# Modulated transformer block with rotary attention and top-8-of-64 expert routing

A Trainium2 kernel in raw Bass, and a series of changes to it. Each change is traced through the code, then its result is given.

The kernel normalises, modulates and attends over four batches of 512 tokens, then routes each token to eight of 64 experts and adds a shared expert. TensorE does the matmuls and transposes, ScalarE the activations and many of the moves out of PSUM, and VectorE the statistics, routing, residual sums and other moves out of PSUM. Pool scatters pair numbers (token times eight plus choice) into a DRAM slot table, which SP reads back into tbl. Expert tiles then run in rounds of eight: Pool gathers rows into eight xg slots up to AHEAD tiles in front and scatters the results from four yb buffers. Every engine runs its own stream, and order between engines comes from counted semaphores, as does that between dependent VectorE instructions.

## The inputs

The reference program's inputs, by name, type and shape:

~~~text
L0_attn_X: float32 [4, 512, 512]
L0_attn_W_in: float32 [1536, 512]
L0_attn_b_in: float32 [1536]
L0_attn_W_out: float32 [512, 512]
L0_attn_b_out: float32 [512]
L0_ffn_gate_w: float32 [64, 512]
L0_ffn_gu_w: float32 [64, 256, 512]
L0_ffn_dp_w: float32 [64, 512, 128]
L0_ffn_sh_gate_w: float32 [128, 512]
L0_ffn_sh_up_w: float32 [128, 512]
L0_ffn_sh_down_w: float32 [512, 128]
L0_ffn_sh_gate1_w: float32 [1, 512]
L0_c: float32 [4, 512]
L0_wmod: float32 [512, 3072]
~~~

## The kernel

This version passes the check below. Parts that the changes do not touch are left out, as marked.

~~~python
from contextlib import ExitStack
import numpy as np
import concourse.bass as bass
from concourse import mybir
ALU = mybir.AluOpType
ACT = mybir.ActivationFunctionType
F32 = mybir.dt.float32
BF16 = mybir.dt.bfloat16
I32 = mybir.dt.int32
U32 = mybir.dt.uint32
P = 128
BATCH = 4
SEQ = 512
D = 512
KC = D // P
TPB = SEQ // P
TOKENS = BATCH * SEQ
TILES = TOKENS // P
ROT = D // 2
HALF = ROT // 2
EXPERTS = 64
TOPK = 8
INNER = 128
EV = EXPERTS + 1
GU = 2 * INNER
WROW = KC * GU + D
WSLOTS = 4
SLOT_COLS = TOKENS // P
PAIRS = TOKENS * TOPK
XW = D + EXPERTS
EXPERT_TILES = TOKENS * TOPK // P + EXPERTS
PLAN = EXPERT_TILES + 8
ROUND = 8
AHEAD = 7
YBUFS = 4
ROUNDS = EXPERT_TILES // ROUND
assert AHEAD <= ROUND == PLAN - EXPERT_TILES
DUMMY_COL = EV * SLOT_COLS
BACK = 5
EARLY = 2
LATE = TOPK - EARLY
BY_PE = 4
NMOD = 6
LN_EPS = 1e-5
NEG = -3.0e38
ROOT_GUESS = 1.8348545e-20
C_ID, C_TRI, C_TRI65, C_FLAT = 0, 128, 256, 256 + EV
CONSTS = C_FLAT + PLAN
class Tally:
    def __init__(self, sem, start=0):
        self.sem, self.start, self.n = sem, start, 0
# ... lines 52 to 55 left out
def build(nc, x_in, w_in, b_col, b_row, w_out, b_out, gates, experts, c_t, w_mod, tables, rope_rows,
          rope_cols, out):
    slots = nc.dram_tensor("slot_table", [P * EXPERTS * SLOT_COLS, 1], I32)
    h2_rows = nc.dram_tensor("h2_rows", [TOKENS, XW], F32)
    y_rows = nc.dram_tensor("y_rows", [PAIRS, D], F32)
    h2t_kept = nc.dram_tensor("h2t_kept", [P, KC * SEQ], F32)
    mod_rows = nc.dram_tensor("mod_rows", [BATCH, NMOD * D], F32)
    ctx = ExitStack()
    with ctx:
        def sb(name, shape, dt=F32):
            return ctx.enter_context(nc.sbuf_tensor(name, shape, dt))
        def sem(name):
            return ctx.enter_context(nc.semaphore(name))
        x = sb("x", [P, TILES * D])
        front = sb("front", [P, KC * NMOD * D])
        region = [front[:, i * KC * D:(i + 1) * KC * D] for i in range(NMOD)]
# ... lines 72 to 103 left out
        tbl = sb("tbl", [P, DUMMY_COL + 1], I32)
        pair = sb("pair", [P, TILES, TOPK], I32)
        first_row = sb("first_row", [P, EXPERTS], I32)
        bqc = sb("bqc", [P, KC])
# ... lines 108 to 111 left out
        stats = sb("stats", [P, TPB, 6])
        mean_var = sb("mean_var", [P, TILES, 2])
        rstd = sb("rstd", [P, TILES])
        shift = sb("shift", [P, TILES])
        std = sb("std", [P, TILES])
        stats2 = sb("stats2", [P, TPB, 6])
        mean_var2 = sb("mean_var2", [P, TPB, 2])
# ... lines 119 to 125 left out
        logit = sb("logit", [P, TPB, EV])
        topv = sb("topv", [P, TPB, TOPK])
        ntop = sb("ntop", [P, TPB])
        replaced = sb("replaced", [P, TPB, EXPERTS])
# ... lines 130 to 136 left out
        sh1 = sb("sh1", [P, TPB])
        gate_sh = sb("gate_sh", [P, TILES])
        rank_i = sb("rank_i", [P, TPB, EXPERTS], I32)
        rank_c = sb("rank_c", [P, TPB, EXPERTS], I32)
        key = sb("key", [P, TPB, EXPERTS])
        ktop = sb("ktop", [P, TILES, TOPK])
        spot = sb("spot", [P, TPB, TOPK], I32)
        spot_p = sb("spot_p", [P, TPB, TOPK], I32)
        spot_c = sb("spot_c", [P, TPB, TOPK], I32)
        place = [sb(f"place{i}", [P, TPB, TOPK], I32) for i in range(2)]
        arow = region[5][0:1, 0:D]
        count_f = sb("count_f", [EV, 1])
# ... lines 149 to 166 left out
        back_at = [((0, 1, 2), (9, 10, 11)), ((3, 4, 5), (12, 13, 14)), ((6, 7, 8), (23, 24, 25)),
                   ((16, 17, 18), (26, 27, 28)), ((20, 21, 22), (29, 30, 31))]
        back_half = [[(wqkv if h[0] >= 20 else front)[:, (h[0] % 20) * D:(h[0] % 20 + LATE // 2) * D]
                      .rearrange("p (k d) -> p k d", k=LATE // 2) for h in halves] for halves in back_at]
        back = [[half[:, k, :] for half in halves for k in range(LATE // 2)] for halves in back_half]
        early = ([wo[:, i, :] for i in range(4)] + [xn[:, i, :] for i in range(4)] + [h2[:, i, :] for i in range(4)]
                 + [rows_a[:, i, :] for i in range(3)] + [rows_b[:, i, :] for i in range(2)] + [bias_kv[:, i, :] for i in range(2)]
                 + [r[:, 2 * i:2 * i + 2, :].rearrange("p a c -> p (a c)") for r in (kcos, ksin) for i in range(2)]
                 + [qcos[:, :], qsin[:, :], shared_act[:, :], shared_inter[:, :]]
                 + [shared_w[:, i * D:(i + 1) * D] for i in range(3)] + [region[5][:, i * D:(i + 1) * D] for i in (2, 3)])
        early = [early[k * TILES:(k + 1) * TILES] for k in range(EARLY)]
        assert all(len(e) == TILES for e in early)
        modr = [h2[0:BATCH, 0:3, :], h2T[0:BATCH, 0:3, :]]
        bout_r = h2[0:BATCH, 3, :]
        first = [h2T[0:BATCH, 3, :], shared_inter[0:BATCH, :]]
        mod_t = [shared_w[0:BATCH, i * D:(i + 1) * D] for i in range(3)]
        bank = [ctx.enter_context(nc.psum_tensor(f"bank{i}", [P, 512], F32)) for i in range(8)]
        mod_bank = [bank[m][0:BATCH, :] for m in (0, 1, 4, 6, 7, 0)]
        s_const = sem("s_const")
        s_cT = sem("s_cT")
        s_small = sem("s_small")
        s_wmod_part = [sem(f"s_wmod0_{k}") for k in range(KC)]
        s_wmod = [sem(f"s_wmod{i}") for i in range(NMOD)]
        s_x0 = sem("s_x0")
        s_x1 = sem("s_x1")
        s_xrest = sem("s_xrest")
        s_win = [sem("s_win_q"), sem("s_win_k"), sem("s_win_v")]
        s_att = sem("s_att")
        s_late = sem("s_late")
        s_modw = sem("s_modw")
        s_rows_a = sem("s_rows_a")
        s_rows_b = sem("s_rows_b")
        s_rows_g = sem("s_rows_g")
        s_prefill = sem("s_prefill")
        s_h2w = sem("s_h2w")
        s_kept = sem("s_kept")
        s_again = sem("s_again")
        s_scat = [sem("s_scat0"), sem("s_scat1")]
        s_tbl = [sem(f"s_tbl{i}") for i in range(4)]
        s_fill = sem("s_fill")
        s_silu = sem("s_silu")
        s_mod = sem("s_mod")
        s_modv = sem("s_modv")
        s_modT = sem("s_modT")
        s_modr = sem("s_modr")
        s_first = sem("s_first")
        s_cst = sem("s_cst")
        s_v = sem("s_v")
        s_vl = sem("s_vl")
        s_va = sem("s_va")
        s_vb = sem("s_vb")
        s_vq = sem("s_vq")
        s_vc = sem("s_vc")
        s_vd = sem("s_vd")
        s_mv = sem("s_mv")
        s_xn = sem("s_xn")
        s_pres = sem("s_pres")
        s_res = sem("s_res")
        s_tpA = sem("s_tpA")
# ... lines 226 to 273 left out
        s_xg = [sem(f"s_xg{i}") for i in range(ROUND)]
        s_gid = sem("s_gid")
        s_sid = sem("s_sid")
        s_wgt = sem("s_wgt")
# ... lines 278 to 287 left out
        s_fl = [[sem(f"s_fl{i}a"), sem(f"s_fl{i}b")] for i in range(BACK)]
        s_early = [sem(f"s_early{k}") for k in range(EARLY)]
        s_esum = sem("s_esum")
        s_ft = sem("s_ft")
        s_fm = sem("s_fm")
# ... lines 293 to 295 left out
        out_view = out.rearrange("(g p) d -> p g d", p=P)
        x_tiles = x[:, :].rearrange("p (g d) -> p g d", g=TILES)
        h2_view = h2_rows[:, 0:D].rearrange("(b i p) d -> b p i d", i=TPB, p=P)
        w_view = h2_rows[:, D:XW].rearrange("(b i p) e -> b p i e", i=TPB, p=P)
        y_view = y_rows[:, :].rearrange("(g p k) d -> g p k d", p=P, k=TOPK)
        def x_at(g):
            return x[:, bass.ds(g * D, D)]
        def mod_row(m, b):
            return mod_rows[b, m * D:(m + 1) * D].unsqueeze(0).to_broadcast([P, D])
        def apart(eng):
            eng.nop(nofuse=True)
        FIRST_TURN = (3, 5, 6, 7)
        LAST = BATCH - 1
        KEPT, HELD = 1, 2
        h2T_of = {0: h2T, KEPT: hT, HELD: h2T, LAST: xn}
        gate_banks = {0: 2, KEPT: 2, HELD: 4, LAST: 0}
        down_banks = {0: (2, 3, 2, 3), KEPT: (2, 3, 6, 7), HELD: (4, 5, 2, 3), LAST: (0, 1, 6, 7)}
        act_of = {0: shared_act[:, :], KEPT: shared_act[:, :], HELD: kv[:, 0, :], LAST: kv[:, 1, :]}
        inter_of = {0: shared_inter[:, :], KEPT: shared_inter[:, :], HELD: kv[:, 2, :], LAST: kv[:, 3, :]}
        HT = TPB // 2
        def finish_h2(eng, b, tiles=range(TPB)):
            eng.wait_ge(s_rows_b, 32 * (b + 1))
            eng.wait_ge(s_tpC, KC * (b + 1))
            for i in tiles:
                eng.tensor_tensor(h2[:, i, :], h2[:, i, :], rows_b[:, 0, :], ALU.mult).then_inc(s_h2m, 1)
                eng.wait_ge(s_h2m, TPB * b + i + 1)
                eng.tensor_tensor(h2[:, i, :], h2[:, i, :], rows_b[:, 1, :], ALU.add).then_inc(s_h2, 1)
        def rounds_used(eng):
            return eng.value_load(rounds_i[0:1, 0:1], min_val=0, max_val=ROUNDS - 1) + 1
        block = ctx.enter_context(nc.Block())
        @block.sync
        def _(sp):
# ... lines 328 to 378 left out
            for b in range(BATCH):
                if b == KEPT:
                    sp.wait_ge(s_h2T, KC * (KEPT + 1))
                    sp.dma_start(h2t_kept[:, :], h2T[:, :, :].rearrange("p c s -> p (c s)")).then_inc(s_kept, 16)
                if b == LAST:
                    sp.wait_ge(s_q, KC * BATCH)
                    sp.wait_ge(s_kept, 16)
                    sp.dma_start(hT.rearrange("p c s -> p (c s)"), h2t_kept[:, :]).then_inc(s_again, 16)
                if b + 2 < BATCH:
                    next_rows_a(b + 2)
                sp.wait_ge(s_h2, TPB * (b + 1))
                sp.dma_start(h2_view[b], h2[:, :, :]).then_inc(s_h2w, 16)
                sp.wait_ge(s_wt, b + 1)
                sp.dma_start(w_view[b], wtok[:, :, :]).then_inc(s_ww, 16)
                if b + 1 < BATCH:
                    load_rows_b(b + 1)
            def load_w(e):
                slot = (e & (WSLOTS - 1)) * WROW
                sp.dma_start(wqkv[:, bass.ds(slot, WROW)], experts[bass.ds(e, 1)].rearrange("o p w -> (o p) w")).then_inc(s_w, 16)
            for e in range(1, WSLOTS + 1):
                if e > 1:
                    sp.wait_ge(s_w, 16 * (e - 1))
                load_w(e)
            for done in s_scat:
                sp.wait_ge(done, 16 * TOPK * TILES // 2)
            for i in range(4):
                n = EXPERTS * SLOT_COLS // 4
                sp.dma_start(tbl[:, SLOT_COLS + i * n:SLOT_COLS + (i + 1) * n],
                             slots[:, :].rearrange("(p c) w -> p (c w)", p=P)[:, i * n:(i + 1) * n]).then_inc(s_tbl[i], 16)
            sp.wait_ge(s_plan, 2)
            def next_w(e):
                done = sp.value_load(cum_i[0:1, bass.ds(e - WSLOTS, 1)], min_val=1, max_val=EXPERT_TILES)
                sp.wait_ge(s_d, done)
                apart(sp)
                sp.wait_ge(s_w, 16 * e - 16)
                apart(sp)
                load_w(e)
            def all_landed(e):
                tiles = sp.value_load(cum_i[0:1, e:e + 1], min_val=e, max_val=EXPERT_TILES)
                for j, landed in enumerate(s_sc):
                    sp.wait_ge(landed, ((tiles + (YBUFS - 1 - j)) >> (YBUFS.bit_length() - 1)) * 16)
                    apart(sp)
            def read_early(k, groups):
                all_landed(EXPERTS - (TOPK - 1 - k))
                for g in groups:
                    sp.dma_start(early[k][g], y_view[g, :, TOPK - 1 - k, :]).then_inc(s_early[k], 16)
            def read_back(g, h):
                sp.dma_start(back_half[g % BACK][h], y_view[g, :, h * LATE // 2:(h + 1) * LATE // 2, :]).then_inc(s_fl[g % BACK][h], 16)
            with sp.Fori(WSLOTS + 1, EXPERTS - 3) as e:
                next_w(e)
            for e in range(EXPERTS - 3, EV):
                next_w(e)
                n = e - (EXPERTS - 3)
                read_early(n // 2, range(TILES // 2 * (n % 2), TILES // 2 * (n % 2 + 1)))
            all_landed(EXPERTS - LATE // 2)
            for g in range(3):
                read_back(g, 1)
            for g in range(3, BACK):
                done = sp.value_load(cum_i[0:1, EXPERTS - BACK + g:EXPERTS - BACK + g + 1], min_val=1, max_val=EXPERT_TILES)
                sp.wait_ge(s_d, done)
                apart(sp)
                read_back(g, 1)
            sp.wait_ge(s_w, 16 * EXPERTS)
            used = rounds_used(sp)
            for landed in s_sc:
                sp.wait_ge(landed, used * (16 * ROUND // YBUFS))
            apart(sp)
            for g in range(BACK):
                read_back(g, 0)
            for g in range(TILES):
                sp.wait_ge(s_fo, g + 1)
                if g + BACK < TILES:
                    for h in range(2):
                        read_back(g + BACK, h)
                sp.dma_start(out_view[:, g:g + 1, :], x_tiles[:, g:g + 1, :]).then_inc(s_out, 16)
            sp.wait_ge(s_out, 16 * TILES)
        @block.gpsimd
        def _(pool):
            pool.iota(tbl[:, :], pattern=[[0, DUMMY_COL + 1]], base=PAIRS, channel_multiplier=0).then_inc(s_fill, 1)
            pool.iota(pair[:, :, :], pattern=[[P * TOPK, TILES], [1, TOPK]], base=0, channel_multiplier=TOPK).then_inc(s_fill, 1)
            pool.iota(first_row[:, :], pattern=[[TOKENS, EXPERTS]], base=0, channel_multiplier=0).then_inc(s_fill, 1)
            def scatter(b, first, last):
                pool.wait_ge(s_place, b + 1)
                for n in range(first, last):
                    i, k = n // TOPK, n % TOPK
                    if b == LAST and n == HT * TOPK:
                        pool.wait_ge(s_place, b + 2)
                    pool.indirect_dma_start(
                        out=slots[:, :], out_offset=bass.IndirectOffsetOnAxis(ap=place[b % 2][:, i, k:k + 1], axis=0),
                        in_=pair[:, b * TPB + i, k:k + 1], in_offset=None).then_inc(s_scat[b % 2], 16)
            def landed(b, n):
                pool.wait_ge(s_scat[b % 2], 16 * (TOPK * TPB * (b // 2) + n))
            pool.wait_ge(s_prefill, 16)
            pool.wait_ge(s_fill, 3)
            for b in range(BATCH - 1):
                for n in range(0, TOPK * TPB, TOPK):
                    scatter(b, n, n + TOPK)
                    landed(b, n + TOPK)
            scatter(LAST, 0, TOPK * TPB)
            pool.wait_ge(s_tbl[0], 16)
            pool.wait_ge(s_plan, 2)
            pool.wait_ge(s_h2w, 16 * BATCH)
            pool.wait_ge(s_ww, 16 * BATCH)
            pool.wait_ge(s_o, TPB * BATCH)
            pool.wait_ge(s_shg, KEPT + 1)
            def gather(t, s):
                if not (isinstance(t, int) and t < ROUND):
                    pool.wait_ge(s_T, t - ROUND + 1)
                    pool.wait_ge(s_wgt, t - ROUND + 1)
                apart(pool)
                pool.indirect_dma_start(
                    out=xg[s], out_offset=None, in_=h2_rows[:, :],
                    in_offset=bass.IndirectOffsetOnAxis(ap=gid[:, s:s + 1], axis=0),
                    bounds_check=TOKENS - 1, oob_is_err=False).then_inc(s_xg[s], 16)
            def put_rows(t, s):
                pool.wait_ge(s_sid, t + 1)
                pool.wait_ge(s_y, t + 1)
                apart(pool)
                pool.indirect_dma_start(
                    out=y_rows[:, :], out_offset=bass.IndirectOffsetOnAxis(ap=sid[:, s:s + 1], axis=0),
                    in_=yb[s % YBUFS], in_offset=None, bounds_check=PAIRS - 1,
                    oob_is_err=False).then_inc(s_sc[s % YBUFS], 16)
            for n in range(AHEAD):
                pool.wait_ge(s_gid, n + 1)
                gather(n, n)
            def round_pool(r):
                for s in range(ROUND):
                    n = s + AHEAD
                    pool.wait_ge(s_gid, r * ROUND + n + 1)
                    gather(r * ROUND + n, n % ROUND)
                    put_rows(r * ROUND + s, s)
            round_pool(0)
            used = rounds_used(pool)
            with pool.Fori(1, ROUNDS) as r:
                with pool.If(r < used):
                    round_pool(r)
            for n in range(AHEAD):
                pool.wait_ge(s_xg[n], used * 16 + 16)
        @block.scalar
        def _(sc):
            sc.wait_ge(s_cT, 16)
            sc.activation(silu_c[:, :], cT[:, :], ACT.Silu).then_inc(s_silu, 1)
            def norm1(b):
                sc.wait_ge(s_mv, b + 1)
                if b:
                    sc.wait_ge(s_tpA, KC * b)
                    sc.wait_ge(s_res, TPB * b)
                for i in range(TPB):
                    sc.activation(xn[:, i, :], x_at(b * TPB + i), ACT.Identity, bias=shift[:, b * TPB + i:b * TPB + i + 1],
                                  scale=rstd[:, b * TPB + i:b * TPB + i + 1]).then_inc(s_xn, 1)
            def turned_h(b, part=range(KC)):
                sc.wait_ge(s_modv, 1)
                if b:
                    sc.wait_ge(s_q, KC * b)
                for c in part:
                    sc.wait_ge(s_tpA, KC * b + c + 1)
                    at = c * BATCH + b
                    sc.activation(hT[:, c, :], bank[c % 2 if b else FIRST_TURN[c]][:, :], ACT.Identity, bias=firstc[:, at:at + 1],
                                  scale=firstc[:, KC * BATCH + at:KC * BATCH + at + 1]).then_inc(s_hT, 1)
            def key_norms(b, tiles=range(TPB)):
                for i in tiles:
                    sc.wait_ge(s_kro, TPB * b + i + 1)
                    if i == 0 and b:
                        sc.wait_ge(s_rn, b)
                    if i == 0 and b == 2:
                        sc.wait_ge(s_shi, 1)
                    if i or b:
                        sc.wait_ge(s_ksq, TPB * b + i)
                    sc.activation(square_junk, kb, ACT.Square, accum_out=ksq[:, i:i + 1]).then_inc(s_ksq, 1)
            def take_q(b, part=range(KC)):
                if b:
                    sc.wait_ge(s_o, TPB * b)
                else:
                    sc.wait_ge(s_small, 32)
                for c in part:
                    sc.wait_ge(s_q, KC * b + c + 1)
                    sc.activation(qT[:, c, :], bank[4 + c % 2][:, :], ACT.Identity,
                                  bias=bqc[:, c:c + 1]).then_inc(s_qT, 1)
# ... lines 557 to 563 left out
            def turned_h2(b, part=range(KC)):
                if b == HELD:
                    sc.wait_ge(s_kept, 16)
                elif b:
                    sc.wait_ge(s_shg, b)
                else:
                    sc.wait_ge(s_modw, 32)
                for c in part:
                    sc.wait_ge(s_tpC, KC * b + c + 1)
                    at = c * BATCH + b
                    sc.activation(h2T[:, c, :], bank[c % 2][:, :], ACT.Identity, scale=secondc[:, at:at + 1],
                                  bias=secondc[:, KC * BATCH + at:KC * BATCH + at + 1]).then_inc(s_h2T, 1)
            def norm2_half(b, j):
                if j == 0:
                    sc.wait_ge(s_h2w, 16 * b)
                sc.wait_ge(s_mv2, b + 1 + j)
                for i in range(HT * j, HT * j + HT):
                    sc.activation(h2[:, i, :], x_at(b * TPB + i), ACT.Identity, bias=shift2[:, i:i + 1],
                                  scale=rstd2[:, i:i + 1]).then_inc(s_xn2, 1)
            def turned_h2_half(b, j):
                sc.wait_ge(s_res, TPB * BATCH)
                for c in range(KC):
                    sc.wait_ge(s_tpC, KC * b + 2 * j + c // 2 + 1)
                    at = c * BATCH + b
                    sc.activation(xn[:, c, HT * P * j:HT * P * (j + 1)],
                                  bank[c // 2][:, HT * P * (c % 2):HT * P * (c % 2 + 1)], ACT.Identity,
                                  scale=secondc[:, at:at + 1],
                                  bias=secondc[:, KC * BATCH + at:KC * BATCH + at + 1]).then_inc(s_h2T, 1)
            def exponents(b):
                if b:
                    sc.wait_ge(s_wt, b)
                sc.wait_ge(s_top, b + 1)
                for i in range(TPB):
                    sc.activation(etop[:, i, :], logit[:, i, 1:EV], ACT.Exp, bias=ntop[:, i:i + 1]).then_inc(s_ex, 1)
                if b:
                    sc.wait_ge(s_gate, b)
                sc.activation(esh[:, :], logit[:, :, 0], ACT.Exp, scale=-1.0).then_inc(s_ex, 1)
            def shared_silu(b):
                sc.wait_ge(s_shg, b + 1)
                if b == KEPT:
                    sc.wait_ge(s_shi, 1)
                sc.wait_ge(s_ksq, TPB * (2 if b == 0 else BATCH))
                sc.activation(act_of[b], bank[gate_banks[b]][:, :], ACT.Silu).then_inc(s_shs, 1)
            norm1(0)
            turned_h(0)
            key_norms(0)
            take_q(0)
            norm1(1)
            turned_h(1)
            for b in range(BATCH):
                if b + 1 < BATCH:
                    norm2(b)
                    key_norms(b + 1, range(0, 1))
                    turned_h2(b, range(0, 2))
                    key_norms(b + 1, range(1, 2))
                    turned_h2(b, range(2, KC))
                    exponents(b)
                    key_norms(b + 1, range(2, TPB))
                    take_q(b + 1)
                else:
                    norm2_half(b, 0)
                    turned_h2_half(b, 0)
                    norm2_half(b, 1)
                    turned_h2_half(b, 1)
                    exponents(b)
                if b + 2 < BATCH:
                    norm1(b + 2)
                    turned_h(b + 2, range(0, 2))
                if b == 0:
                    shared_silu(0)
                if b + 2 < BATCH:
                    turned_h(b + 2, range(2, KC))
            for b in range(1, BATCH):
                shared_silu(b)
            def take_x(t, s):
                sc.wait_ge(s_T, t + 1)
                if not (isinstance(t, int) and t < 4):
                    sc.wait_ge(s_G, t - 3)
                sc.activation(h2T[:, s % 4, :], bank[s % 2][:, :], ACT.Copy).then_inc(s_xT, 1)
            def silu(t, s):
                sc.wait_ge(s_G, t + 1)
                if not (isinstance(t, int) and t < 2):
                    sc.wait_ge(s_in, t - 1)
                sc.activation(act[s % 2], bank[2 + s % 2][:, 0:INNER], ACT.Silu).then_inc(s_sl, 1)
            def own_pairs(t, r, s):
                col = sc.value_load(plan[0:1, 0, bass.ds(t, 1)], min_val=0, max_val=DUMMY_COL)
                if not (isinstance(t, int) and t < ROUND):
# ... lines 651 to 663 left out
            for i in range(4):
                sc.wait_ge(s_tbl[i], 16)
            round_act(0)
            used = rounds_used(sc)
# ... lines 668 to 671 left out
        def _(ve):
# ... lines 673 to 679 left out
            def one_over_root(t, n, to, last, cols=slice(0, TPB)):
# ... lines 681 to 683 left out
                for i in range(3):
                    step(t, ve.scalar_tensor_tensor(out=corr[:, n, cols], in0=to, scalar=-0.5, in1=to, op0=ALU.mult, op1=ALU.mult))
                    step(t, ve.tensor_tensor(corr[:, n, cols], corr[:, n, cols], var[:, n, cols], ALU.mult))
                    done = ve.scalar_tensor_tensor(out=to, in0=corr[:, n, cols], scalar=1.5, in1=to, op0=ALU.add, op1=ALU.mult)
                    if last is None or i < 2:
                        step(t, done)
                    else:
                        done.then_inc(last, 1)
            def stats1(b):
                t = Tally(s_vl, (2 * TPB + 13) * b)
                at = slice(b * TPB, (b + 1) * TPB)
                if b:
                    ve.wait_ge(s_mv, b)
                for i in range(TPB):
                    a = t.mark(ve.bn_stats(stats[:, i, :], x_at(b * TPB + i)))
                for i in range(TPB):
                    ve.wait_ge(s_vl, a - TPB + 1 + i)
                    apart(ve)
                    c = t.mark(ve.bn_aggr(mean_var[:, b * TPB + i, :], stats[:, i, :]))
                ve.wait_ge(s_vl, c)
                step(t, ve.tensor_scalar(var[:, 0, :], mean_var[:, at, 1], LN_EPS, None, ALU.add))
                one_over_root(t, 0, rstd[:, at], None)
                step(t, ve.tensor_tensor(std[:, at], var[:, 0, :], rstd[:, at], ALU.mult))
                ve.scalar_tensor_tensor(out=shift[:, at], in0=mean_var[:, at, 0], scalar=-1.0, in1=rstd[:, at],
                                        op0=ALU.mult, op1=ALU.mult).then_inc(s_mv, 1)
            def residual(b, tiles=range(TPB)):
                for i in tiles:
                    g = b * TPB + i
                    ve.wait_ge(s_rows_a, 48 * (b + 1))
                    ve.wait_ge(s_xn, g + 1)
                    if g:
                        ve.wait_ge(s_res, g)
                    ve.scalar_tensor_tensor(out=res_t, in0=rows_a[:, 1, :], scalar=std[:, g:g + 1], in1=xn[:, i, :],
                                            op0=ALU.add, op1=ALU.mult).then_inc(s_pres, 1)
                    ve.wait_ge(s_pres, g + 1)
                    ve.scalar_tensor_tensor(out=x_at(g), in0=res_t, scalar=mean_var[:, g, 0:1], in1=rows_a[:, 2, :],
                                            op0=ALU.add, op1=ALU.add).then_inc(s_res, 1)
            ve.wait_ge(s_x0, 16)
            stats1(0)
            ve.wait_ge(s_const, 16)
            ve.tensor_copy(tri_bf[:, :], const[:, C_TRI:C_TRI + P]).then_inc(s_cst, 1)
# ... lines 725 to 744 left out
            VA = TPB * 6 + 11
            VQ = 4 + 1
# ... lines 747 to 791 left out
            def take_sums(b):
                ve.wait_ge(s_ar, b + 1)
                if b:
                    ve.wait_ge(s_as, b)
                ve.tensor_copy(arow[:, :], bank[7][0:1, :]).then_inc(s_arow, 1)
            def weigh_w_out(b):
                t = Tally(s_vq, VQ * b + VQ - 1)
                ve.wait_ge(s_as, b + 1)
                ve.wait_ge(s_rows_a, 48 * (b + 1))
                if b:
                    ve.wait_ge(s_woa, KC * b)
                step(t, ve.tensor_copy(asum[:, :], bank[6][:, 0:KC]))
                if b:
                    ve.wait_ge(s_o, TPB * b)
                for k in range(KC):
                    ve.scalar_tensor_tensor(out=woa[:, k, :], in0=wo[:, k, :], scalar=asum[:, k:k + 1],
                                            in1=rows_a[:, 0, :], op0=ALU.mult, op1=ALU.mult).then_inc(s_woa, 1)
            VD = 5 + TPB
# ... lines 810 to 814 left out
            def places(b):
                t = Tally(s_vd, VD * b)
                flat = lambda a: a[:, :, :].rearrange("p i e -> p (i e)")
                ve.wait_ge(s_rk, TPB * (b + 1))
                ve.wait_ge(s_fill, 3)
                step(t, ve.tensor_copy(rank_i[:, :, :], bank[6][:, 8:8 + TPB * EV].rearrange("p (i e) -> p i e", e=EV)[:, :, 1:EV]))
                ve.nop().then_inc(s_rd, 1)
                step(t, ve.tensor_tensor(rank_c[:, :, :], rank_i[:, :, :],
                                         first_row[:, :].unsqueeze(1).to_broadcast([P, TPB, EXPERTS]), ALU.bitwise_or))
                ve.scalar_tensor_tensor(out=key[:, :, :], in0=rank_c[:, :, :], scalar=1.0, in1=mask[:, :, 1:EV],
                                        op0=ALU.add, op1=ALU.mult).then_inc(s_key, 1)
                ve.wait_ge(s_key, b + 1)
                for i in range(TPB):
                    c = t.mark(ve.max(ktop[:, b * TPB + i, :], key[:, i, :]))
                ve.wait_ge(s_vd, c)
                if b >= 2:
                    ve.wait_ge(s_scat[b % 2], 16 * TOPK * TPB * (b // 2))
                spots(b, slice(0, TPB), t)
                assert t.n == VD, t.n
# ... lines 834 to 846 left out
            VB = 3 * TPB + 12
# ... lines 848 to 860 left out
            def roots2(b):
                t = Tally(s_vb, VB * b + 3 * TPB)
                step(t, ve.tensor_scalar(var[:, 1, :], mean_var2[:, :, 1], LN_EPS, None, ALU.add))
                one_over_root(t, 1, rstd2[:, :], None)
                ve.scalar_tensor_tensor(out=shift2[:, :], in0=mean_var2[:, :, 0], scalar=-1.0,
                                        in1=rstd2[:, :], op0=ALU.mult, op1=ALU.mult).then_inc(s_mv2, 1)
                assert t.n == VB - 3 * TPB
# ... lines 868 to 895 left out
            def places_half(b, j, t):
                at = slice(HT * j, HT * j + HT)
                ve.wait_ge(s_rk, TPB * b + HT * (j + 1))
                if j == 0:
                    ve.wait_ge(s_scat[b % 2], 16 * TOPK * TPB * (b // 2))
                step(t, ve.tensor_copy(rank_i[:, at, :],
                                       bank[6][:, 8:8 + TPB * EV].rearrange("p (i e) -> p i e", e=EV)[:, at, 1:EV]))
# ... lines 903 to 913 left out
            VC = 3 + 3 * TPB
# ... lines 915 to 941 left out
            def shared_sum(b, tiles=range(TPB)):
                ve.wait_ge(s_rows_g, 16 * BATCH)
                for i in tiles:
                    g = b * TPB + i
                    ve.wait_ge(s_shd, g + 1)
                    if g:
                        ve.wait_ge(s_shx, g)
                    ve.scalar_tensor_tensor(out=shared_out, in0=bank[down_banks[b][i]][:, :], scalar=gate_sh[:, g:g + 1],
                                            in1=rows_g[:, b, :], op0=ALU.mult, op1=ALU.mult).then_inc(s_sht, 1)
                    ve.wait_ge(s_sht, g + 1)
                    ve.tensor_tensor(x_at(g), x_at(g), shared_out, ALU.add).then_inc(s_shx, 1)
            ve.wait_ge(s_att, 16 * 3)
            keys_values(0)
            key_roots(0)
            residual(0)
            ve.wait_ge(s_x1, 16)
            stats1(1)
            away_from_zero(5, modr[1][:, 2, :])
            t0.mark(ve.tensor_scalar(modr[1][:, 0, :], mod_bank[4], 1.0, None, ALU.add))
            step(t0, ve.tensor_copy(modr[1][:, 1, :], mod_bank[3]))
            ve.nop().then_inc(s_modr, 1)
            ve.wait_ge(s_late, 16 * 4)
            rope_queries(0)
            take_sums(0)
            ve.wait_ge(s_modT, 2)
            ve.tensor_copy(secondc[:, :], bank[0][:, 0:2 * KC * BATCH]).then_inc(s_modv, 1)
            ve.wait_ge(s_xrest, 16 * (BATCH - 2))
            stats1(2)
            weigh_w_out(0)
            for b in range(BATCH):
                if b + 1 < BATCH:
                    for i in range(TPB):
                        add_x(b, i)
                        if b == 1:
                            shared_sum(0, range(i, i + 1))
                        if i + 1 < TPB:
                            residual(b + 1, range(i, i + 1))
                    roots2(b)
                    keys_values(b + 1, range(0, 2))
                    residual(b + 1, range(TPB - 1, TPB))
                    if b == 0:
                        stats1(LAST)
                    choose(b)
                    keys_values(b + 1, range(2, 3))
                    places(b)
                    keys_values(b + 1, range(3, 4))
                    key_roots(b + 1)
                    weights(b)
                    rope_queries(b + 1)
                    take_sums(b + 1)
                    finish_h2(ve, b, range(0, HT))
                    weigh_w_out(b + 1)
                    finish_h2(ve, b, range(HT, TPB))
                    if b == 0:
                        shared_inner(0)
                else:
                    tb, tc, td = Tally(s_vb, VB * b), Tally(s_vc, VC * b), Tally(s_vd, VD * b)
                    add_x(b, 0, tb)
                    add_x(b, 1, tb)
                    roots2_half(b, 0, tb)
                    add_x(b, 2, tb)
                    add_x(b, 3, tb)
                    roots2_half(b, 1, tb)
                    for j in range(2):
                        choose_half(b, j, tc)
                        places_half(b, j, td)
                    finish_h2(ve, b)
                    weights(b)
                    ve.wait_ge(s_cnt, 1)
# ... lines 1011 to 1034 left out
                    shared_sum(KEPT)
                    shared_inner(LAST)
                    shared_sum(HELD)
            def tokens(t, n):
                col = ve.value_load(plan[0:1, 0, bass.ds(t, 1)], min_val=0, max_val=DUMMY_COL)
                if not (isinstance(t, int) and t < ROUND):
                    ve.wait_ge(s_T, t - ROUND + 1)
                ve.tensor_scalar(gid[:, n:n + 1], tbl[:, bass.ds(col, 1)], TOPK.bit_length() - 1, None,
                                 ALU.logical_shift_right).then_inc(s_gid, 1)
            def gated(t, s):
                ve.wait_ge(s_wgt, t + 1)
# ... lines 1046 to 1051 left out
            def take_y(t, r, s):
                ve.wait_ge(s_d, t + 1)
                if not (isinstance(t, int) and t < YBUFS):
                    ve.wait_ge(s_sc[s % YBUFS], 16 * (ROUND // YBUFS) * r + 16 * (s // YBUFS))
                ve.tensor_copy(yb[s % YBUFS], bank[4 + s % 2][:, :]).then_inc(s_y, 1)
            def take_inter(t, s):
                ve.wait_ge(s_I, t + 1)
                if not (isinstance(t, int) and t < 2):
                    ve.wait_ge(s_d, t - 1)
                ve.tensor_copy(iT[s % 2], bank[6 + s % 2][:, 0:P]).then_inc(s_iT, 1)
            def round_ve(r):
                for s in range(ROUND):
                    t = r * ROUND + s
                    tokens(t + AHEAD, (s + AHEAD) % ROUND)
                    if not (isinstance(t, int) and t < 1):
                        take_inter(t - 1, (s - 1) % 2)
                    gated(t, s)
                    if not (isinstance(t, int) and t < 2):
                        take_y(t - 2, r if s >= 2 else r - 1, (s - 2) % ROUND)
            shared_sum(BATCH - 1)
            ve.wait_ge(s_plan, 2)
            for i in range(4):
                ve.wait_ge(s_tbl[i], 16)
            for n in range(AHEAD):
                tokens(n, n)
            round_ve(0)
            used = rounds_used(ve)
            with ve.Fori(1, ROUNDS) as r:
                with ve.If(r < used):
                    round_ve(r)
            take_inter(used * ROUND - 1, ROUND - 1)
            take_y(used * ROUND - 2, used - 1, ROUND - 2)
            take_y(used * ROUND - 1, used - 1, ROUND - 1)
            for k in range(EARLY):
                ve.wait_ge(s_early[k], 16 * TILES)
            for g in range(TILES):
                ve.tensor_tensor(early[0][g], early[0][g], early[1][g], ALU.add).then_inc(s_esum, 1)
            tf = Tally(s_fm)
            for g in range(TILES):
                part = back[g % BACK]
                ve.wait_ge(s_fl[g % BACK][1], 16 * (g // BACK + 1))
                step(tf, ve.tensor_tensor(part[4], part[4], part[5], ALU.add))
                ve.wait_ge(s_esum, g + 1)
                step(tf, ve.tensor_tensor(part[4], part[4], early[0][g], ALU.add))
                ve.wait_ge(s_ft, g + 1)
                step(tf, ve.tensor_tensor(part[4], part[4], bank[g % BACK][:, :], ALU.add))
                step(tf, ve.tensor_tensor(part[4], part[4], rows_g[:, g // TPB, :], ALU.mult))
                ve.tensor_tensor(x_at(g), x_at(g), part[4], ALU.add).then_inc(s_fo, 1)
        @block.tensor
        def _(pe):
            pe.wait_ge(s_silu, 1)
            def modulate(m):
                if m:
                    pe.wait_ge(s_wmod[m], 16)
                for k in range(KC):
                    if m == 0:
                        pe.wait_ge(s_wmod_part[k], 16)
# ... lines 1109 to 1140 left out
            def keys_values(b, *groups):
                pe.wait_ge(s_hT, KC * (b + 1))
                if b >= 2:
                    pe.wait_ge(s_sht, TPB)
                for i, j in groups or [(i, j) for i in range(TPB) for j in range(2)]:
                    if i or b:
                        pe.wait_ge(s_kvr, 2 * TPB * b + 2 * (i - 1) + j + 1)
                    for k in range(KC):
                        mm = pe.matmul(bank[2 + j][:, :], hT[:, k, i * P:(i + 1) * P],
                                       win[:, k, (j + 1) * D:(j + 2) * D], start=(k == 0), stop=(k == KC - 1))
                    mm.then_inc(s_kv, 1)
# ... lines 1152 to 1230 left out
            def shared_gate_up(b, halves=range(2)):
                pe.wait_ge(s_shw, 16)
                if b == KEPT:
                    pe.wait_ge(s_again, 16)
                if b == LAST:
                    pe.wait_ge(s_h2T, KC * b + 2 * KC)
                if b == HELD:
                    pe.wait_ge(s_or, TPB * BATCH)
                pe.wait_ge(s_kvr, 2 * TPB * (2 if b == 0 else BATCH))
                if b == KEPT:
                    pe.wait_ge(s_sht, TPB)
# ... lines 1242 to 1248 left out
            def shared_down(b, tiles=range(TPB)):
                pe.wait_ge(s_shi, b + 1)
                for i in tiles:
# ... lines 1252 to 1255 left out
                    if b == HELD and i >= 2:
                        pe.wait_ge(s_sht, TPB * KEPT + i - 1)
                    if b == LAST and i >= 2:
                        pe.wait_ge(s_sht, TPB * KEPT + i + 1)
                    pe.matmul(bank[down_banks[b][i]][:, :], inter_of[b][:, i * P:(i + 1) * P], shared_w[:, KC * GU:WROW],
# ... lines 1261 to 1292 left out
            for b in range(BATCH):
                for i in range(TPB):
# ... lines 1295 to 1297 left out
                    if b == 1:
                        shared_down(0, range(i, i + 1))
                if b == LAST:
                    turn_h2_half(b, 0)
                    score_half(b, 0)
# ... lines 1303 to 1305 left out
                    rank(b, range(HT, TPB))
                else:
                    keys_values(b + 1, (0, 0), (0, 1), (1, 0))
                    turn_h2(b, range(0, 2))
# ... lines 1310 to 1337 left out
            shared_down(KEPT)
            shared_gate_up(LAST)
            shared_down(HELD)
            shared_down(LAST)
            def turn(t, r, s):
                pe.wait_ge(s_xg[s], 16 * (r + 1))
# ... lines 1344 to 1368 left out
            def round_pe(r):
                again = not isinstance(r, int)
                w, loaded = {}, {}
                if again:
                    for i in range(3):
                        w[i - 2] = pe.snap(kept[i], min_val=0, max_val=(WSLOTS - 1) * WROW)
                    loaded[0] = pe.snap(kept[3], min_val=16, max_val=16 * EXPERTS)
                else:
                    w[0], loaded[0] = expert_of(r * ROUND)
                for s in range(ROUND):
# ... lines 1379 to 1391 left out
            pe.wait_ge(s_plan, 2)
            pe.wait_ge(s_shx, TILES)
            turn(0, 0, 0)
            turn(1, 0, 1)
# ... lines 1396 to 1402 left out
            for n in range(2):
                down(end - 2 + n, n, pe.snap(kept[n], min_val=0, max_val=(WSLOTS - 1) * WROW))
            for g in range(TILES):
                if g >= BACK:
                    pe.wait_ge(s_fo, g - BACK + 1)
# ... lines 1408 to 1448 left out
def kernel(**inputs):
# ... lines 1450 to 1453 left out
    for name, a in _layout(inputs).items():
        arrays[f"in_{name}"] = a
        args.append(nc.dram_tensor(f"in_{name}", a.shape, mybir.dt.from_np(a.dtype), kind="ExternalInput").ap())
    out = nc.dram_tensor("out_dram", (TOKENS, D), F32, kind="ExternalOutput").ap()
# ... lines 1458 to 1461 left out
~~~

## The check

Each version is built for the chip and then run in the instruction-level simulator with its race detector on. The run must end, and the outputs must be finite and agree with the reference within bounds. A version can fail by a data race (a PSUM bank conflict among them), a semaphore race, a deadlock, NaN or inf, wrong values, a read of memory that it has not written, or a refusal by the build. The simulator fills memory that was never written with NaN and refuses most reads of bytes that still belong to an earlier tile.

## Change 1, to the kernel above

~~~diff
--- before.py
+++ after.py
@@ -503,9 +503,9 @@
                 gather(n, n)
             def round_pool(r):
                 for s in range(ROUND):
-                    n = s + AHEAD
-                    pool.wait_ge(s_gid, r * ROUND + n + 1)
-                    gather(r * ROUND + n, n % ROUND)
+                    for n in ([AHEAD, AHEAD + 1] if s == 0 else [s + AHEAD + 1] if s + 1 < ROUND else []):
+                        pool.wait_ge(s_gid, r * ROUND + n + 1)
+                        gather(r * ROUND + n, n % ROUND)
                     put_rows(r * ROUND + s, s)
             round_pool(0)
             used = rounds_used(pool)
@@ -607,8 +607,9 @@
             norm1(0)
             turned_h(0)
             key_norms(0)
-            take_q(0)
+            take_q(0, range(0, 3))
             norm1(1)
+            take_q(0, range(3, KC))
             turned_h(1)
             for b in range(BATCH):
                 if b + 1 < BATCH:
~~~

The change has round_pool issue two gathers before the first put_rows and none before the last, and places norm1(1) between the third and fourth chunks of take_q(0). Two things are to be checked: whether the waits on s_gid, s_T and s_wgt before each earlier gather can be met without the put_rows that now follows, and whether norm1(1)'s waits can be met before the fourth query chunk is taken.

For tile t = r * ROUND + s the new order issues gather(t + 8) before `put_rows(r * ROUND + s, s)`; a round still covers n = 7 to 14, and s = 7 issues none. That gather needs s_gid at t + 9, and s_T and s_wgt at t + 1. put_rows(t) itself needs s_y at t + 1 from take_y(t), which VectorE issues after gated(t), which waits for s_wgt at t + 1, and after tokens(t + 8), which waits for s_T at t + 1 and raises s_gid to t + 9. The gather therefore adds no condition that put_rows(t) did not already have, with the same earlier gathers and puts issued.

norm1(1) waits for s_tpA at 4, which turned_h(0) has already seen on ScalarE. It also waits for s_res at 4 from residual(0) and s_mv at 2 from stats1(1). Those wait on s_rows_a, s_x1, s_xn at 4 and VectorE's own counts, none on s_qT, and precede `rope_queries(0)`. All three waits can thus be met before the fourth chunk, and since norm1(1) writes xn while that chunk writes qT, neither disturbs the other.

Verdict: it passes the check.

Result: the version passed the check.

## Change 2, to the kernel above

~~~diff
--- before.py
+++ after.py
@@ -474,7 +474,10 @@
                 for n in range(0, TOPK * TPB, TOPK):
                     scatter(b, n, n + TOPK)
                     landed(b, n + TOPK)
-            scatter(LAST, 0, TOPK * TPB)
+            for n in range(0, TOPK * TPB, 4):
+                if n >= 8:
+                    landed(LAST, n - 4)
+                scatter(LAST, n, n + 4)
             pool.wait_ge(s_tbl[0], 16)
             pool.wait_ge(s_plan, 2)
             pool.wait_ge(s_h2w, 16 * BATCH)
@@ -607,8 +610,9 @@
             norm1(0)
             turned_h(0)
             key_norms(0)
-            take_q(0)
+            take_q(0, range(0, 3))
             norm1(1)
+            take_q(0, range(3, KC))
             turned_h(1)
             for b in range(BATCH):
                 if b + 1 < BATCH:
@@ -619,7 +623,10 @@
                     turned_h2(b, range(2, KC))
                     exponents(b)
                     key_norms(b + 1, range(2, TPB))
-                    take_q(b + 1)
+                    take_q(b + 1, range(0, 3))
+                    if b + 2 < BATCH:
+                        norm1(b + 2)
+                    take_q(b + 1, range(3, KC))
                 else:
                     norm2_half(b, 0)
                     turned_h2_half(b, 0)
@@ -627,7 +634,6 @@
                     turned_h2_half(b, 1)
                     exponents(b)
                 if b + 2 < BATCH:
-                    norm1(b + 2)
                     turned_h(b + 2, range(0, 2))
                 if b == 0:
                     shared_silu(0)
@@ -965,9 +971,8 @@
             take_sums(0)
             ve.wait_ge(s_modT, 2)
             ve.tensor_copy(secondc[:, :], bank[0][:, 0:2 * KC * BATCH]).then_inc(s_modv, 1)
+            weigh_w_out(0)
             ve.wait_ge(s_xrest, 16 * (BATCH - 2))
-            stats1(2)
-            weigh_w_out(0)
             for b in range(BATCH):
                 if b + 1 < BATCH:
                     for i in range(TPB):
@@ -979,8 +984,8 @@
                     roots2(b)
                     keys_values(b + 1, range(0, 2))
                     residual(b + 1, range(TPB - 1, TPB))
-                    if b == 0:
-                        stats1(LAST)
+                    if b + 2 < BATCH:
+                        stats1(b + 2)
                     choose(b)
                     keys_values(b + 1, range(2, 3))
                     places(b)
@@ -1070,10 +1075,11 @@
                         take_y(t - 2, r if s >= 2 else r - 1, (s - 2) % ROUND)
             shared_sum(BATCH - 1)
             ve.wait_ge(s_plan, 2)
-            for i in range(4):
-                ve.wait_ge(s_tbl[i], 16)
+            ve.wait_ge(s_tbl[0], 16)
             for n in range(AHEAD):
                 tokens(n, n)
+            for i in range(1, 4):
+                ve.wait_ge(s_tbl[i], 16)
             round_ve(0)
             used = rounds_used(ve)
             with ve.Fori(1, ROUNDS) as r:
~~~

The change paces the last batch's scatters in groups of four, moves stats1 and norm1 calls for batches 2 and 3, and starts tokens after s_tbl[0] alone. Two things are to be checked: whether each landed(LAST, n - 4) count on s_scat[1] is reached only by the scatters it names, and whether the first AHEAD tokens calls read only tbl columns covered by s_tbl[0].

Batch 1 leaves s_scat[1] at 32 * 16 = 512, and `landed(b, n + TOPK)` makes Pool wait for all of it before batch 2. Batch 3 also increments `s_scat[b % 2]`, which is s_scat[1]. At n = 8 Pool has issued scatters 0 to 3 and 4 to 7, so eight DMAs are in flight and can carry the count to 640. landed(LAST, 4) waits for 16 * (32 + 4) = 576, meaning the first four.

The DMA page of the Trainium skill says that a DMA's 16 engines finish independently and that increments of a later DMA in flight can fill the count of an earlier one. Increments of scatters 4 to 7 can therefore meet 576, so the wait names no definite set: a semaphore race. A chip would lose only pacing, since SP still waits for the full 1024 on each semaphore.

The tokens calls come after this point. s_tbl[0] covers tbl columns 16 to 271, and seven tiles with at least one per expert stay below column 128.

Verdict: it fails with a semaphore race.

Result: the version failed with a semaphore race.

~~~text
SemaphoreRace: Pool (I-931) waits for semaphore $130 s_scat1 >= 576, which can be met by Pool (I-907) (incremented it to 528), Pool (I-910) (incremented it to 544), Pool (I-913) (incremented it to 560), Pool (I-916) (incremented it to 576) and also by Pool (I-920) (incremented it to 592), Pool (I-923) (incremented it to 608), Pool (I-926) (incremented it to 624), Pool (I-929) (incremented it to 640): on hardware the wait may pass after either.
~~~

## Change 3, to the kernel above

~~~diff
--- before.py
+++ after.py
@@ -979,8 +979,8 @@
                     roots2(b)
                     keys_values(b + 1, range(0, 2))
                     residual(b + 1, range(TPB - 1, TPB))
-                    if b == 0:
-                        stats1(LAST)
+                    if b + 2 < BATCH:
+                        stats1(b + 2)
                     choose(b)
                     keys_values(b + 1, range(2, 3))
                     places(b)
@@ -1070,10 +1070,11 @@
                         take_y(t - 2, r if s >= 2 else r - 1, (s - 2) % ROUND)
             shared_sum(BATCH - 1)
             ve.wait_ge(s_plan, 2)
-            for i in range(4):
-                ve.wait_ge(s_tbl[i], 16)
+            ve.wait_ge(s_tbl[0], 16)
             for n in range(AHEAD):
                 tokens(n, n)
+            for i in range(1, 4):
+                ve.wait_ge(s_tbl[i], 16)
             round_ve(0)
             used = rounds_used(ve)
             with ve.Fori(1, ROUNDS) as r:
~~~

The change calls stats1(b + 2) in the loop wherever b + 2 < BATCH, instead of stats1(LAST) at b == 0, and runs the first AHEAD tokens calls after s_tbl[0] alone. Two things are to be checked: whether the increments of s_vl and s_mv match the starting counts each stats1 call assumes, and whether those tokens calls read only tbl columns that s_tbl[0] covers.

`t = Tally(s_vl, (2 * TPB + 13) * b)` lets each stats1 call start 21 counts after the previous one. The line `stats1(2)` before the loop stays, so batches 0, 1 and 2 have taken s_vl to 63 and s_mv to 3. At b = 0 the loop calls stats1(b + 2), which is stats1(2) again, with start 42.

The repeat's `ve.wait_ge(s_mv, b)` asks for 2 and passes. Its four bn_stats write stats[:, 0:4, :], and the first bn_aggr waits for s_vl at 43, which the first stats1(2) reached long ago. Nothing then orders bn_aggr's read of stats[:, 0, :] after the bn_stats just issued. The VectorE page of the Trainium skill says that issue order does not make a same-engine read-after-write safe, so this is a data race on stats.

The repeat would also raise s_mv to 4 before batch 3 has its statistics; that follows later. The first tokens calls stay in the first experts' columns, inside the 16 to 271 that s_tbl[0] covers.

Verdict: it fails with a data race.

Result: the version failed with a data race.

~~~text
RaceCondition: Single-core race (core 0)
READ(stats) without proper synchronization with prior op WRITE(stats) which is DVE instruction #198, but this READ is only synchronized with DVE instructions through #196.
Prior Instruction I-2690 : DVE BNStats wait:S[s_mv]>=2 out=[dt.float32@stats_set:[[24, 128], [1, 6]]] in=[dt.float32@x_set+4096:[[8192, 128], [1, 512]]]  update:S[s_vl]++1
Current Instruction I-2696 : DVE BNStatsAggregate out=[dt.float32@mean_var_set+16:[[32, 128], [1, 2]]] in=[dt.float32@stats_set:[[24, 128], [1, 6]]]  update:S[s_vl]++1
~~~

## Change 4, on top of change 1

~~~diff
--- before.py
+++ after.py
@@ -202,6 +202,7 @@
         s_kept = sem("s_kept")
         s_again = sem("s_again")
         s_scat = [sem("s_scat0"), sem("s_scat1")]
+        s_scat_last = [sem("s_scat_last0"), sem("s_scat_last1")]
         s_tbl = [sem(f"s_tbl{i}") for i in range(4)]
         s_fill = sem("s_fill")
         s_silu = sem("s_silu")
@@ -399,8 +400,10 @@
                 if e > 1:
                     sp.wait_ge(s_w, 16 * (e - 1))
                 load_w(e)
-            for done in s_scat:
-                sp.wait_ge(done, 16 * TOPK * TILES // 2)
+            sp.wait_ge(s_scat[0], 16 * TOPK * TPB * 2)
+            sp.wait_ge(s_scat[1], 16 * TOPK * TPB)
+            for done in s_scat_last:
+                sp.wait_ge(done, 16 * TOPK * TPB // 2)
             for i in range(4):
                 n = EXPERTS * SLOT_COLS // 4
                 sp.dma_start(tbl[:, SLOT_COLS + i * n:SLOT_COLS + (i + 1) * n],
@@ -474,7 +477,10 @@
                 for n in range(0, TOPK * TPB, TOPK):
                     scatter(b, n, n + TOPK)
                     landed(b, n + TOPK)
-            scatter(LAST, 0, TOPK * TPB)
+            for n in range(0, TOPK * TPB, 4):
+                if n >= 8:
+                    pool.wait_ge(s_scat_last[n // 4 % 2], 64 * (n // 8))
+                scatter(LAST, n, n + 4)
             pool.wait_ge(s_tbl[0], 16)
             pool.wait_ge(s_plan, 2)
             pool.wait_ge(s_h2w, 16 * BATCH)
@@ -620,7 +626,10 @@
                     turned_h2(b, range(2, KC))
                     exponents(b)
                     key_norms(b + 1, range(2, TPB))
-                    take_q(b + 1)
+                    take_q(b + 1, range(0, 3))
+                    if b + 2 < BATCH:
+                        norm1(b + 2)
+                    take_q(b + 1, range(3, KC))
                 else:
                     norm2_half(b, 0)
                     turned_h2_half(b, 0)
@@ -628,7 +637,6 @@
                     turned_h2_half(b, 1)
                     exponents(b)
                 if b + 2 < BATCH:
-                    norm1(b + 2)
                     turned_h(b + 2, range(0, 2))
                 if b == 0:
                     shared_silu(0)
@@ -966,9 +974,8 @@
             take_sums(0)
             ve.wait_ge(s_modT, 2)
             ve.tensor_copy(secondc[:, :], bank[0][:, 0:2 * KC * BATCH]).then_inc(s_modv, 1)
+            weigh_w_out(0)
             ve.wait_ge(s_xrest, 16 * (BATCH - 2))
-            stats1(2)
-            weigh_w_out(0)
             for b in range(BATCH):
                 if b + 1 < BATCH:
                     for i in range(TPB):
@@ -980,8 +987,8 @@
                     roots2(b)
                     keys_values(b + 1, range(0, 2))
                     residual(b + 1, range(TPB - 1, TPB))
-                    if b == 0:
-                        stats1(LAST)
+                    if b + 2 < BATCH:
+                        stats1(b + 2)
                     choose(b)
                     keys_values(b + 1, range(2, 3))
                     places(b)
@@ -1071,10 +1078,11 @@
                         take_y(t - 2, r if s >= 2 else r - 1, (s - 2) % ROUND)
             shared_sum(BATCH - 1)
             ve.wait_ge(s_plan, 2)
-            for i in range(4):
-                ve.wait_ge(s_tbl[i], 16)
+            ve.wait_ge(s_tbl[0], 16)
             for n in range(AHEAD):
                 tokens(n, n)
+            for i in range(1, 4):
+                ve.wait_ge(s_tbl[i], 16)
             round_ve(0)
             used = rounds_used(ve)
             with ve.Fori(1, ROUNDS) as r:
~~~

The change adds the s_scat_last semaphores, on which Pool paces the last batch's scatters and SP waits, moves stats1 and norm1 calls, and starts tokens after s_tbl[0]. Two things are to be checked: whether the last batch's scatters raise s_scat_last to the counts that Pool and SP wait for, and whether the first AHEAD tokens calls read only tbl columns covered by s_tbl[0].

The scatter's line is untouched: `in_=pair[:, b * TPB + i, k:k + 1], in_offset=None).then_inc(s_scat[b % 2], 16)`. For b = 3 it raises s_scat[1], from 512 upward. The diff creates s_scat_last and adds waits on it in Pool and SP, but it gives no DMA that semaphore, so both stay at 0.

In the last batch Pool issues scatters 0 to 3 and 4 to 7 without the new wait. At n = 8 it waits for s_scat_last[0], index 8 // 4 % 2 = 0, at 64 * (8 // 8) = 64. Landings of the eight scatters raise s_scat[1] to 640 and leave s_scat_last[0] at 0, so Pool stops and scatters 8 to 31 are never issued.

SP passes s_scat[0] at 1024 and s_scat[1] at 512, then waits for s_scat_last[0] at 256, also for ever. The tbl loads never start, s_tbl stays at 0, and VectorE's `ve.wait_ge(s_tbl[0], 16)` and ScalarE's s_tbl waits cannot pass. The tokens calls, whose columns lie in chunk 0's 16 to 271, are never reached: a deadlock.

Verdict: it deadlocks.

Result: the version deadlocked.

~~~text
DeadlockException: Deadlock detected!
simulate(): machine quiescent with 23 timeline(s) still parked — deadlock:
  The program has branches, so an instruction said to be still to come may never run.
  Core 0: PL is stuck at I-933 (EventSemaphore, just before kernel
~~~

## Change 5, on top of change 1

~~~diff
--- before.py
+++ after.py
@@ -202,6 +202,7 @@
         s_kept = sem("s_kept")
         s_again = sem("s_again")
         s_scat = [sem("s_scat0"), sem("s_scat1")]
+        s_scat_last = [sem("s_scat_last0"), sem("s_scat_last1")]
         s_tbl = [sem(f"s_tbl{i}") for i in range(4)]
         s_fill = sem("s_fill")
         s_silu = sem("s_silu")
@@ -399,8 +400,10 @@
                 if e > 1:
                     sp.wait_ge(s_w, 16 * (e - 1))
                 load_w(e)
-            for done in s_scat:
-                sp.wait_ge(done, 16 * TOPK * TILES // 2)
+            sp.wait_ge(s_scat[0], 16 * TOPK * TPB * 2)
+            sp.wait_ge(s_scat[1], 16 * TOPK * TPB)
+            for done in s_scat_last:
+                sp.wait_ge(done, 16 * TOPK * TPB // 2)
             for i in range(4):
                 n = EXPERTS * SLOT_COLS // 4
                 sp.dma_start(tbl[:, SLOT_COLS + i * n:SLOT_COLS + (i + 1) * n],
@@ -465,7 +468,8 @@
                         pool.wait_ge(s_place, b + 2)
                     pool.indirect_dma_start(
                         out=slots[:, :], out_offset=bass.IndirectOffsetOnAxis(ap=place[b % 2][:, i, k:k + 1], axis=0),
-                        in_=pair[:, b * TPB + i, k:k + 1], in_offset=None).then_inc(s_scat[b % 2], 16)
+                        in_=pair[:, b * TPB + i, k:k + 1], in_offset=None).then_inc(
+                            s_scat[b % 2] if b < LAST else s_scat_last[n // 4 % 2], 16)
             def landed(b, n):
                 pool.wait_ge(s_scat[b % 2], 16 * (TOPK * TPB * (b // 2) + n))
             pool.wait_ge(s_prefill, 16)
@@ -474,7 +478,10 @@
                 for n in range(0, TOPK * TPB, TOPK):
                     scatter(b, n, n + TOPK)
                     landed(b, n + TOPK)
-            scatter(LAST, 0, TOPK * TPB)
+            for n in range(0, TOPK * TPB, 4):
+                if n >= 8:
+                    pool.wait_ge(s_scat_last[n // 4 % 2], 64 * (n // 8))
+                scatter(LAST, n, n + 4)
             pool.wait_ge(s_tbl[0], 16)
             pool.wait_ge(s_plan, 2)
             pool.wait_ge(s_h2w, 16 * BATCH)
@@ -620,7 +627,10 @@
                     turned_h2(b, range(2, KC))
                     exponents(b)
                     key_norms(b + 1, range(2, TPB))
-                    take_q(b + 1)
+                    take_q(b + 1, range(0, 3))
+                    if b + 2 < BATCH:
+                        norm1(b + 2)
+                    take_q(b + 1, range(3, KC))
                 else:
                     norm2_half(b, 0)
                     turned_h2_half(b, 0)
@@ -628,7 +638,6 @@
                     turned_h2_half(b, 1)
                     exponents(b)
                 if b + 2 < BATCH:
-                    norm1(b + 2)
                     turned_h(b + 2, range(0, 2))
                 if b == 0:
                     shared_silu(0)
@@ -966,9 +975,8 @@
             take_sums(0)
             ve.wait_ge(s_modT, 2)
             ve.tensor_copy(secondc[:, :], bank[0][:, 0:2 * KC * BATCH]).then_inc(s_modv, 1)
+            weigh_w_out(0)
             ve.wait_ge(s_xrest, 16 * (BATCH - 2))
-            stats1(2)
-            weigh_w_out(0)
             for b in range(BATCH):
                 if b + 1 < BATCH:
                     for i in range(TPB):
@@ -980,8 +988,8 @@
                     roots2(b)
                     keys_values(b + 1, range(0, 2))
                     residual(b + 1, range(TPB - 1, TPB))
-                    if b == 0:
-                        stats1(LAST)
+                    if b + 2 < BATCH:
+                        stats1(b + 2)
                     choose(b)
                     keys_values(b + 1, range(2, 3))
                     places(b)
@@ -1071,10 +1079,11 @@
                         take_y(t - 2, r if s >= 2 else r - 1, (s - 2) % ROUND)
             shared_sum(BATCH - 1)
             ve.wait_ge(s_plan, 2)
-            for i in range(4):
-                ve.wait_ge(s_tbl[i], 16)
+            ve.wait_ge(s_tbl[0], 16)
             for n in range(AHEAD):
                 tokens(n, n)
+            for i in range(1, 4):
+                ve.wait_ge(s_tbl[i], 16)
             round_ve(0)
             used = rounds_used(ve)
             with ve.Fori(1, ROUNDS) as r:
~~~

The change counts the last batch's scatters on two alternating s_scat_last semaphores, paces them in fours, moves stats1 and norm1 calls, and starts tokens after s_tbl[0]. Two things are to be checked: whether each s_scat_last wait names a count reached only when every scatter issued on that semaphore has landed, and whether the first AHEAD tokens calls read only tbl columns covered by s_tbl[0].

Scatter n of batch 3 increments s_scat_last[n // 4 % 2], so groups of four alternate and each adds 64. At n = 8 the wait is 64 on semaphore 0, where only group 0 was issued; at n = 16 it is 128, for groups 0 and 2; at n = 24 it is 192. Odd groups match at n = 12, 20 and 28. Each wait equals everything issued on its semaphore. SP's 256 is four groups, and its 1024 and 512 on s_scat are batches 0 and 2, and batch 1.

SP's chunk 0 fills tbl columns 16 to 271, groups 1 to 16 of SLOT_COLS = 16. VectorE raises tiles_f to at least 1.0 for each of experts 1 to 64, so the first e experts hold at least e tiles, and tiles 0 to 6 lie in experts 1 to 7, below column 128. The other chunks are waited for before round_ve(0).

stats1 runs once per batch, in order, so its s_vl starts 0, 21, 42 and 63 hold. norm1(2) needs s_tpA at 8, which turned_h(1) has already seen, and s_mv at 3 and s_res at 8, both raised before `rope_queries(b + 1)` at b = 0; norm1(3) is served alike at b = 1.

Verdict: it passes the check.

Result: the version passed the check.

## Change 6, on top of change 5

~~~diff
--- before.py
+++ after.py
@@ -627,10 +627,7 @@
                     turned_h2(b, range(2, KC))
                     exponents(b)
                     key_norms(b + 1, range(2, TPB))
-                    take_q(b + 1, range(0, 3))
-                    if b + 2 < BATCH:
-                        norm1(b + 2)
-                    take_q(b + 1, range(3, KC))
+                    take_q(b + 1)
                 else:
                     norm2_half(b, 0)
                     turned_h2_half(b, 0)
~~~

The change replaces the two partial take_q(b + 1) calls and the norm1(b + 2) call between them, in the ScalarE loop, with one whole take_q(b + 1). Two things are to be checked: whether s_xn reaches the counts that residual awaits in every batch, and whether each turned_h(b + 2) finds its s_tpA counts reached by transposes of that batch's xn.

In ScalarE's stream `.then_inc(s_xn, 1)` stands in norm1, four increments per call. After the diff the calls left are norm1(0) and norm1(1), so s_xn ends at 8. residual(2, ...) on VectorE waits for `s_xn, g + 1`, and g is 8 to 11, so it needs 9 to 12. Those counts are never reached.

norm1 waits for s_tpA at KC * b before it overwrites xn, so s_tpA counts four turned chunks per batch, and batches 0 and 1 give 8. ScalarE at b = 0 still calls `turned_h(b + 2, range(0, 2))`, whose first chunk waits for s_tpA at 4 * 2 + 0 + 1 = 9. TensorE has no third batch of xn to turn, because norm1 would have to write it and raise s_xn to 9.

ScalarE therefore stops in turned_h(2). Its next call, `shared_silu(0)`, raises s_shs and is never issued, so VectorE's shared_inner(0) at the end of b = 0 has no activation to use. Past it residual(2) would still lack its ninth s_xn: a deadlock over a producer that no longer exists.

Verdict: it deadlocks.

Result: the version deadlocked.

~~~text
DeadlockException: Deadlock detected!
simulate(): machine quiescent with 16 timeline(s) still parked — deadlock:
  The program has branches, so an instruction said to be still to come may never run.
  Core 0: PE is stuck at I-4998 (Matmult, kernel.py:1146): s_xn (Sem153) is 8 and must be >= 9. Everything found on this core that adds to it has run; ACT I-1373 (Activation, kernel.py:534) is the last in program order.
  Core 0: DVE is stuck at I-2857 (TensorTensor, kernel.py:948): s_shs (Sem178) is 0 and must be >= 1. ACT I-1438 (Activation, kernel.py:613) would add 1, but comes 4 instructions after I-1433, where ACT is stuck; 3 more instructions would add to it.
  Core 0: ACT is stuck at I-1433 (Activation, kernel.py:543): s_tpA (Sem156) is 8
~~~
